# A change to a kernel

A Trainium2 kernel in raw Bass. Each change is traced through the code before it is run; then its result is given, and at the end why.

## The inputs

From the reference program:

~~~python
kernel_name = 'mk_pixart_resid_d2_seqx_r2_3b6e33'
~~~

The reference program's inputs, by name, type and shape:

~~~text
x: float32 [4, 2048, 512]
ctx_1024: float32 [4, 77, 512]
condB_tau: float32 [4]
fside_BxS2_0: float32 [4, 77]
L0_xcond_Wq: float32 [512, 512]
L0_xcond_bq: float32 [512]
L0_xcond_Wk: float32 [512, 512]
L0_xcond_bk: float32 [512]
L0_xcond_Wv: float32 [512, 512]
L0_xcond_bv: float32 [512]
L0_xcond_Wo: float32 [512, 512]
L0_xcond_bo: float32 [512]
L0_ffn_Win: float32 [512, 64]
L0_ffn_bin_: float32 [64]
L0_ffn_W1: float32 [64, 16]
L0_ffn_b1: float32 [64, 16]
L0_ffn_W2: float32 [64, 16]
L0_ffn_b2: float32 [64]
L0_ffn_Wout: float32 [64, 512]
L0_ffn_bout: float32 [512]
L1_xcond_Wq: float32 [512, 512]
L1_xcond_bq: float32 [512]
L1_xcond_Wk: float32 [512, 512]
L1_xcond_bk: float32 [512]
L1_xcond_Wv: float32 [512, 512]
L1_xcond_bv: float32 [512]
L1_xcond_Wo: float32 [512, 512]
L1_xcond_bo: float32 [512]
L1_ffn_ln_w: float32 [512]
L1_ffn_ln_b: float32 [512]
L1_ffn_Wqkv: float32 [1536, 512]
L1_ffn_Wout_l: float32 [512, 512]
L1_ffn_rt_q: float32 [1, 512]
L1_ffn_rt_kv: float32 [1, 512]
L1_ffn_gamma: float32 [512]
L1_ffn_Wq: float32 [512, 512]
L1_ffn_Wkv: float32 [1024, 512]
L1_ffn_Wout_h: float32 [512, 512]
L1_ffn_null_kv: float32 [2, 8, 64]
L1_ffn_null_q: float32 [512]
~~~

## The kernel

This version passes the check below. Parts that the changes do not touch are left out, as marked.

~~~python
import math
from collections import deque
from contextlib import ExitStack
import concourse.bass as bass
from concourse import mybir
ALU = mybir.AluOpType
ACT = mybir.ActivationFunctionType
X = mybir.AxisListType.X
F = mybir.dt.float32
I32 = mybir.dt.int32
B, S, D = 4, 2048, 512
NK = 77
NQ, NKV = 256, 512
NT = B * S // 128
NB = NT // 4
ITERS = 50
OFF3 = (0, 103, 205)
SEGS = ((0, 0, 0, 77, 0, 0), (0, 1, 0, 26, 77, 33),
        (1, 1, 26, 51, 0, 0), (1, 2, 0, 52, 51, 33),
        (2, 2, 52, 25, 1, 0), (2, 3, 0, 77, 26, 33))
LOGK = (math.log(NQ * 9.0 / 8.0), math.log(NKV * 9.0 / 8.0))
class Flow:
    def __init__(self, nc, stack):
        self.nc, self.stack = nc, stack
        self.sem, self.val, self.seen = {}, {}, {}
    def tick(self, ins, name, by=1):
        if name not in self.sem:
            self.sem[name] = self.stack.enter_context(self.nc.semaphore(name))
            self.val[name] = 0
        ins.then_inc(self.sem[name], by)
        self.val[name] += by
        return (name, self.val[name])
    def need(self, eng, *tokens):
        for t in tokens:
            if t is None:
                continue
            if isinstance(t, list):
                self.need(eng, *t)
                continue
            name, v = t
            key = (str(eng.engine), name)
            if self.seen.get(key, 0) < v:
                eng.wait_ge(self.sem[name], v)
                self.seen[key] = v
    def all(self):
        return list(self.val.items())
class Slots:
    def __init__(self, n):
        self.n, self.i, self.free = n, 0, [[] for _ in range(n)]
    def take(self):
        k = self.i % self.n
        self.i += 1
        toks, self.free[k] = self.free[k], None
        assert toks is not None, "taken before it was given back"
        return k, toks
    def give(self, k, *toks):
        self.free[k] = (self.free[k] or []) + list(toks)
class Later:
    def __init__(self):
        self.q = deque()
    def add(self, gen):
        self.q.append(gen)
        return gen
    def piece(self, n=1):
        for _ in range(n):
            while self.q:
                try:
                    next(self.q[0])
                    break
                except StopIteration:
                    self.q.popleft()
    def finish(self, gen):
        while gen in self.q:
            self.piece()
    def drain(self):
        while self.q:
            for _ in self.q[0]:
                pass
            self.q.popleft()
def last(ap, n):
    return ap.unsqueeze(2).broadcast_to([ap.shape[0], ap.shape[1], n])
def mid(ap, n):
    return ap.unsqueeze(1).broadcast_to([ap.shape[0], n, ap.shape[1]])
def build(nc, a, out, parts="ABC"):
    PE, V, A, G, SY = nc.tensor, nc.vector, nc.scalar, nc.gpsimd, nc.sync
    with ExitStack() as top:
        fl = Flow(nc, top)
        tick, need = fl.tick, fl.need
        def dram(name, shape):
            return nc.dram_tensor(name, shape, F, kind="Internal").ap()
# ... lines 91 to 95 left out
        def alloc(stack):
            return lambda name, shape, dt=F: stack.enter_context(nc.sbuf_tensor(name, shape, dt))
        def load(dst, src, name, eng=SY):
            return tick(eng.dma_start(dst, src), name, 16)
        sb = alloc(top)
        psS = top.enter_context(nc.psum_tensor("psS", [128, 4, 512], F))
        psT = top.enter_context(nc.psum_tensor("psT", [128, 2, 512], F))
        psM = top.enter_context(nc.psum_tensor("psM", [128, 2, 512], F))
        Ts, Ms = Slots(2), Slots(2)
# ... lines 105 to 108 left out
        cols = sb("cols", [128, 16])
# ... lines 110 to 122 left out
        xn = sb("xn", [128, 2, D])
        Xn = Slots(2)
        On = sb("On", [128, 2, D])
        Ons = Slots(2)
        OT = sb("OT", [128, 2, 4, 128])
        OTs = Slots(2)
        rc = sb("rc", [128, 2, 8])
        Rc = Slots(2)
        def ln_stats(tiles, ready):
            k, w = Ln.take()
            need(V, w)
            for t in range(4):
                need(V, ready(t))
                tok = tick(V.bn_stats(st[:, k, t, :], tiles(t)), "v.bnstats")
            yield
            need(V, tok)
            for t in range(4):
                tok = tick(V.bn_aggr(mv[:, k, t, :], st[:, k, t, :]), "v.bnaggr")
            need(V, tok)
            tok = tick(V.tensor_scalar(ve[:, k, :], mv[:, k, :, 1], 1e-5, None, ALU.add), "v.vareps")
            need(G, tok, t_mhalf)
            tok = tick(G.tensor_tensor(rs[:, k, :], ve[:, k, :], mhalf[:, 0:4], ALU.pow), "g.rstd")
            yield
            return k, tok
        def ln_apply(k, t, x, t_rs, t_x):
            kx, w = Xn.take()
            need(V, w, t_rs, t_x)
            tok = tick(V.tensor_scalar(xn[:, kx, :], x, mv[:, k, t, 0:1], rs[:, k, t:t + 1],
                                       ALU.subtract, ALU.mult), "v.lnapply")
            if t == 3:
                Ln.give(k, tok)
            return kx, tok
        def turn4(src, t_src, give, dst, w_dst, name):
            kt, w = Ts.take()
            need(PE, w, t_src, t_ident)
            for c in range(4):
                m = PE.transpose(psT[:, kt, 128 * c:128 * c + 128], src[:, 128 * c:128 * c + 128], ident[:, :])
            tok = tick(m, "pe." + name)
            give(tok)
            need(A, tok, w_dst)
            te = tick(A.copy(dst, psT[:, kt, :].rearrange("p (c n) -> p c n", c=4)), "a." + name)
            Ts.give(kt, te)
            return te
        def mms(outp, pairs, w):
            need(PE, w)
            for i, (l, r) in enumerate(pairs):
                m = PE.matmul(outp, l, r, start=(i == 0), stop=(i == len(pairs) - 1))
            return m
        with ExitStack() as pa:
            sb = alloc(pa)
            Wq = [sb(f"Wq{L}", [128, 4, D]) for L in (0, 1)]
            Wo = [sb(f"Wo{L}", [128, 4, D]) for L in (0, 1)]
            bq = sb("bq", [128, 2, 4])
            bo = [sb(f"bo{L}", [128, D]) for L in (0, 1)]
            cF = sb("cF", [128, D])
            rt = sb("rt", [128, 2, D])
            KT = [sb(f"KT{L}", [128, 4, B * NK]) for L in (0, 1)]
            KB = [[sb(f"KB{L}{s}", [128, 4, 4 * NK]) for s in (0, 1)] for L in (0, 1)]
            VB = [[sb(f"VB{L}{s}", [103, 4, 3, 66]) for s in (0, 1)] for L in (0, 1)]
            Win = sb("Win", [128, 4, 128])
            Wout = sb("Wout", [128, D])
            fcol = sb("fcol", [128, 32])
            dlt = sb("dlt", [128, B, NK])
            XB = sb("XB", [128, 4, 4, D])
            xT = sb("xT", [128, 2, 4, D])
            QT = sb("QT", [128, 2, 4, D])
            Sb = sb("Sb", [128, 2, 16 * NK])
            PT = sb("PT", [103, 12, 128])
            mx = sb("mx", [128, 2, 16])
            sT = sb("sT", [128, 2, D])
            hh = sb("hh", [128, 2, D])
            acc = sb("acc", [128, D])
            junk = sb("junk", [128, D])
            zx = sb("zx", [128, D])
            sx = sb("sx", [128, 6])
            vx = sb("vx", [128, NT])
            XTs, QTs, Ss, STs, Hs, SPs = Slots(2), Slots(2), Slots(2), Slots(2), Slots(2), Slots(4)
            free = {"acc": [], "PT": [], "x": {}}
            t_w = {}
            for L in (0, 1):
                load(Wq[L][:, :, :], a[f"wq{L}"], f"ld.w{L}")
                load(Wo[L][:, :, :], a[f"wo{L}"], f"ld.w{L}")
                t_w[L] = load(bo[L][:, :], a[f"bo{L}"], f"ld.w{L}")
            load(bq[:, :, :], a["bq"], "ld.small")
            load(dlt[:, :, :], a["delta"], "ld.small")
            load(rt[:, :, :], a["rt"], "ld.small")
            load(Win[:, :, :], a["win"], "ld.small")
            load(Wout[:, :], a["wout"], "ld.small")
            load(fcol[:, :], a["fcol"], "ld.small")
            load(cF[:, :], a["bout"], "ld.small")
            t_small = load(cols[:, :], a["cols"], "ld.small")
            xin = a["x"].rearrange("(n t p) d -> n p t d", t=4, p=128)
            def load_x(blk):
                need(SY, free["x"].get(blk - 4))
                return load(XB[:, blk % 4, :, :], xin[blk], f"ld.x{blk % 4}")
            t_x = {0: load_x(0), 1: load_x(1)}
            ctxT = XB[:, 2, :, 0:B * NK]
            wk = xT[:, 0, :, :]
            wv = xT[:, 1, :, :]
            stage = sb("vstage", [NK, 16, 33])
            cc = XB[:, 3, :, :]
            t_c = load(ctxT, a["ctxT"], "ld.ctx")
            load(cc[0:NK, 0, :], a["bv0"], "ld.ctx")
            load(cc[0:NK, 1, :], a["bv1"], "ld.ctx")
            t_c = load(cc[:, 2, 0:16], a["kcol"], "ld.ctx")
            kc = cc[:, 2, 0:16]
            t_zero = []
            for L in (0, 1):
                for s in (0, 1):
                    t_zero.append(tick(V.memset(KB[L][s][:, :, :], 0.0), "v.zero"))
                    t_zero.append(tick(V.memset(VB[L][s][:, :, :, :], 0.0), "v.zero"))
            t_one = tick(V.memset(stage[:, :, :], 1.0), "v.one")
            need(V, t_small, t_c)
            t_d = tick(V.tensor_scalar(dlt[:, :, :], dlt[:, :, :], 1.0 / math.sqrt(32.0), None, ALU.mult), "v.setup")
            t_t = tick(V.tensor_scalar(cc[:, 2, 16:20], kc[:, 8:12], 1.0 / math.sqrt(32.0), None, ALU.mult), "v.setup")
            tau = cc[:, 2, 16:20]
            b1e = cc[:, 2, 32:40]
            t_f = tick(V.scalar_tensor_tensor(b1e, fcol[:, 0:8], fcol[:, 24:25], fcol[:, 8:16],
                                              ALU.mult, ALU.add), "v.setup")
            need(V, t_f)
            t_f = tick(V.tensor_copy(fcol[:, 8:16], b1e), "v.setup")
            t_b = tick(V.tensor_copy(cc[0:64, 2, 128:256], fcol[0:64, 25:26].broadcast_to([64, 128])), "v.setup")
            km, w = Ms.take()
            need(PE, t_b, t_small)
            tok = tick(mms(psM[:, km, :], [(cc[0:64, 2, 128:256], Wout[0:64, :])], w), "pe.setup")
            need(V, tok)
            t_cF = tick(V.tensor_tensor(cF[:, :], psM[:, km, :], cF[:, :], ALU.add), "v.setup")
            Ms.give(km, t_cF)
            t_KT, t_V, f_k, f_v, f_stage = {}, {}, [], [], [t_one]
            for L in (0, 1):
                need(SY, f_k)
                t_wk = load(wk, a[f"wk{L}"], "ld.wk")
                need(SY, f_v)
                t_wv = load(wv, a[f"wv{L}"], "ld.wv")
                for c in range(4):
                    km, w = Ms.take()
                    need(PE, t_wk, t_c)
                    tok = tick(mms(psM[:, km, 0:B * NK], [(wk[:, k, 128 * c:128 * c + 128], ctxT[:, k, :])
                                                          for k in range(4)], w), "pe.setup")
                    need(V, tok, t_t)
                    for b in range(B):
                        tok2 = tick(V.tensor_scalar(KT[L][:, c, NK * b:NK * b + NK], psM[:, km, NK * b:NK * b + NK],
                                                    kc[:, 4 * L + c:4 * L + c + 1], tau[:, b:b + 1],
                                                    ALU.add, ALU.mult), "v.KT")
                    Ms.give(km, tok2)
                f_k = [tok]
                t_KT[L] = tok2
                for b in range(B):
                    km, w = Ms.take()
                    need(PE, t_wv)
                    tok = tick(mms(psM[0:NK, km, :], [(ctxT[:, k, NK * b:NK * b + NK], wv[:, k, :])
                                                      for k in range(4)], w), "pe.setup")
                    need(V, tok, f_stage)
                    tok2 = tick(V.tensor_tensor(stage[:, :, 0:32],
                                                psM[0:NK, km, :].rearrange("p (h d) -> p h d", h=16),
                                                cc[0:NK, L, :].rearrange("p (h d) -> p h d", h=16), ALU.add), "v.V")
                    Ms.give(km, tok2)
                    need(SY, tok2)
                    tok2 = tick(SY.dma_start(Vd[L, b].rearrange("h k e -> k h e"), stage[:, :, :]), "st.V", 16)
                    f_stage = [tok2]
                    need(V, tok2)
                    t_V[L] = tok2
                f_v = [tok]
            for i in (-2, -1):
                free["x"][i] = fl.all()
            for i in (0, 1):
                XTs.give(i, f_k + f_v)
            KVs = {0: Slots(2), 1: Slots(2)}
            kv = {}
            def load_kv(L, b):
                k, w = KVs[L].take()
                need(V, w, t_zero, t_KT[L])
                for i in range(4):
                    tk = tick(V.tensor_copy(KB[L][k][32 * i:32 * i + 32, :, NK * i:NK * i + NK],
                                            KT[L][32 * i:32 * i + 32, :, NK * b:NK * b + NK]), f"v.KB{L}")
                yield
                need(SY, w, t_zero, t_V[L])
                for c, i, k0, n, r0, c0 in SEGS:
                    tv = load(VB[L][k][r0:r0 + n, :, c, c0:c0 + 33],
                              Vd[L, b].rearrange("(g i) k e -> i k g e", i=4)[i, k0:k0 + n], f"ld.VB{L}")
                kv[L, b] = (k, tk, tv)
                yield
            class Blk:
                pass
            blks = {}
            def prep(blk, L, row, t_row, proj):
                bk = blks[blk]
                xb = XB[:, blk % 4, :, :]
                k, t_rs = yield from ln_stats(lambda t: xb[:, t, :], lambda t: bk.ready[t])
                kx, w = XTs.take()
                te = []
                ready = []
                for t in range(4):
                    kn, tn = ln_apply(k, t, xb[:, t, :], t_rs, bk.ready[t])
                    need(G, tn, t_row)
                    ready.append(tick(G.tensor_tensor(xb[:, t, :], xb[:, t, :], row, ALU.add), "g.bias"))
                    te.append(turn4(xn[:, kn, :], tn, lambda tok, kn=kn: Xn.give(kn, tok),
                                    xT[:, kx, :, 128 * t:128 * t + 128], w, "xT"))
                    yield
                bk.ready = ready
                yield from proj(bk, kx, te[-1])
            def qproj(L):
                def go(bk, kx, te):
                    kq, wq_ = QTs.take()
                    for c in range(4):
                        km, w = Ms.take()
                        need(PE, te, t_w[L])
                        tok = tick(mms(psM[:, km, :], [(Wq[L][:, k, 128 * c:128 * c + 128], xT[:, kx, k, :])
                                                       for k in range(4)], w), "pe.Q")
                        need(A, tok, wq_, t_small)
                        tq = tick(A.activation(QT[:, kq, c, :], psM[:, km, :], ACT.Identity, bias=bq[:, L, c:c + 1]), "a.Q")
                        Ms.give(km, tq)
                        yield
                    XTs.give(kx, tok)
                    bk.q = (kq, tq)
                return go
            def ffn(bk, kx, te):
                ks, w1 = STs.take()
                km, w = Ms.take()
                need(PE, te, t_small)
                tok = tick(mms(psM[:, km, :], [(Win[:, k, :], xT[:, kx, k, :]) for k in range(4)], w), "pe.win")
                XTs.give(kx, tok)
                need(A, tok, w1)
                ts = tick(A.copy(sT[:, ks, :], psM[:, km, :]), "a.sT")
                Ms.give(km, ts)
                yield
                need(A, ts, t_f)
                need(V, free["acc"])
                for j in range(8):
                    kh, w = Hs.take()
                    need(A, w)
                    th = tick(A.activation(hh[:, kh, :], sT[:, ks, :], ACT.Relu, bias=fcol[:, 8 + j:9 + j],
                                           scale=fcol[:, j:j + 1]), "a.relu")
                    need(V, th)
                    if j == 0:
                        ta = tick(V.tensor_scalar(acc[:, :], hh[:, kh, :], fcol[:, 16:17], None, ALU.mult), "v.acc")
                    else:
                        need(V, ta)
                        ta = tick(V.scalar_tensor_tensor(acc[:, :], hh[:, kh, :], fcol[:, 16 + j:17 + j], acc[:, :],
                                                         ALU.mult, ALU.add), "v.acc")
                    Hs.give(kh, ta)
                    if j % 2:
                        yield
                STs.give(ks, th)
                for t in range(4):
                    km, w = Ms.take()
                    need(PE, ta)
                    tok = tick(mms(psM[:, km, :], [(acc[:, 128 * t:128 * t + 128], Wout[:, :])], w), "pe.wout")
                    need(V, tok, bk.ready[t])
                    x = XB[:, bk.i % 4, t, :]
                    bk.ready[t] = tick(V.tensor_tensor(x, psM[:, km, :], x, ALU.add), "v.x")
                    Ms.give(km, bk.ready[t])
                    yield
                free["acc"] = [tok]
            class Tile:
                pass
            def scores(t):
                L, bk, b = t.L, t.bk, t.b
                if t.tl == 0:
                    need(PE, bk.q[1])
                kb, tk, tv = kv[L, b]
                t.s, w_s = Ss.take()
                kq = bk.q[0]
                for g in range(4):
                    kp, w = SPs.take()
                    need(PE, tk)
                    t.tq = tick(mms(psS[:, kp, 0:308], [(QT[:, kq, g, 128 * t.tl:128 * t.tl + 128],
                                                         KB[L][kb][:, g, :])], w), "pe.S")
                    need(V, t.tq, w_s, t_d)
                    tok = tick(V.tensor_tensor(Sb[:, t.s, 308 * g:308 * g + 308].rearrange("p (i k) -> p i k", i=4),
                                               psS[:, kp, 0:308].rearrange("p (i k) -> p i k", i=4),
                                               mid(dlt[:, b, :], 4), ALU.add), "v.Sadd")
                    SPs.give(kp, tok)
                if t.tl == 3:
                    QTs.give(kq, t.tq)
                sv = Sb[:, t.s, :].rearrange("p (h k) -> p h k", h=16)
                need(V, tok)
                tok = tick(V.tensor_reduce(mx[:, t.s, :], sv, X, ALU.max), "v.max")
                need(G, tok)
                t.sub = tick(G.tensor_tensor(sv, sv, last(mx[:, t.s, :], NK), ALU.subtract), "g.sub")
            def softexp(t):
                need(A, t.sub)
                t.exp = tick(A.activation(Sb[:, t.s, :], Sb[:, t.s, :], ACT.Exp), "a.exp")
            def ptrans(t, g):
                kt, w = Ts.take()
                need(PE, w, t.exp)
                for c in range(3):
                    o = 308 * g + OFF3[c]
                    m = PE.transpose(psT[0:103, kt, 128 * c:128 * c + 128], Sb[:, t.s, o:o + 103], ident[:, :])
                tok = tick(m, "pe.PT")
                if g == 3:
                    Ss.give(t.s, tok)
                need(A, tok, free["PT"])
                t.pt = tick(A.copy(PT[:, 3 * g:3 * g + 3, :],
                                   psT[0:103, kt, 0:384].rearrange("p (c n) -> p c n", c=3)), "a.PT")
                Ts.give(kt, t.pt)
            def pv(t):
                kb, tk, tv = kv[t.L, t.b]
                t.o, w_o = Ons.take()
                for hf in range(2):
                    km, w = Ms.take()
                    need(PE, w, t.pt, tv)
                    for j in range(2):
                        g = 2 * hf + j
                        for c in range(3):
                            o = 132 * j + 33 * c
                            m = PE.matmul(psM[:, km, o:o + 66], PT[:, 3 * g + c, :], VB[t.L][kb][:, g, c, :],
                                          start=(j == 0 and c == 0), stop=(j == 1 and c == 2), skip_group_check=True)
                    tok = tick(m, "pe.PV")
                    ov = psM[:, km, 0:264].rearrange("p (h e) -> p h e", e=33)
                    kr, wr = Rc.take()
                    need(V, tok, w_o, wr)
                    tr = tick(V.reciprocal(rc[:, kr, :], ov[:, :, 32]), "v.rc")
                    need(V, tr)
                    t.on = tick(V.tensor_tensor(On[:, t.o, 256 * hf:256 * hf + 256].rearrange("p (h d) -> p h d", h=8),
                                                ov[:, :, 0:32], last(rc[:, kr, :], 32), ALU.mult), "v.On")
                    Rc.give(kr, t.on)
                    Ms.give(km, t.on)
                free["PT"] = [tok]
                if t.lastkv:
                    KVs[t.L].give(kb, tok, t.tq)
            def otrans(t):
                t.ot, w = OTs.take()
                t.te = turn4(On[:, t.o, :], t.on, lambda tok: Ons.give(t.o, tok), OT[:, t.ot, :, :], w, "OT")
            def wo(t):
                km, w = Ms.take()
                need(PE, t.te, t_w[t.L])
                tok = tick(mms(psM[:, km, :], [(OT[:, t.ot, c, :], Wo[t.L][:, c, :]) for c in range(4)], w), "pe.Wo")
                OTs.give(t.ot, tok)
                bk = t.bk
                x = XB[:, bk.i % 4, t.tl, :]
                need(V, tok, bk.ready[t.tl])
                tx = tick(V.tensor_tensor(x, psM[:, km, :], x, ALU.add), "v.x")
                Ms.give(km, tx)
                if t.L == 0:
                    bk.new[t.tl] = tx
                    if t.tl == 3:
                        bk.ready = bk.new
                    return
                n = 4 * bk.i + t.tl
                need(SY, tx, x3_tok.get(n - 8))
                x3_tok[n] = tick(SY.dma_start(X3d[128 * n:128 * n + 128, :], x), f"st.x3{n % 8}", 16)
                need(V, tx, free.get("sx"))
                tok = tick(V.bn_stats(sx[:, :], x), "v.sx")
                need(V, tok)
                tok = tick(V.bn_aggr(mvx[:, n, :], sx[:, :]), "v.sx")
                need(V, tok)
                tok = tick(V.tensor_scalar(vx[:, n:n + 1], mvx[:, n, 1:2], 1e-5, None, ALU.add), "v.sx")
                free["sx"] = [tok]
                need(G, tok, t_mhalf)
                t.rx = tick(G.tensor_tensor(rsx[:, n:n + 1], vx[:, n:n + 1], mhalf[:, 0:1], ALU.pow), "g.rx")
            def route_scores(t):
                if t.L == 0:
                    return
                n = 4 * t.bk.i + t.tl
                x = XB[:, t.bk.i % 4, t.tl, :]
                need(V, t.rx, free.get("junk"))
                ts = tick(V.tensor_scalar(zx[:, :], x, mvx[:, n, 0:1], rsx[:, n:n + 1], ALU.subtract, ALU.mult), "v.s")
                for r in range(2):
                    need(V, ts)
                    ts = tick(V.tensor_tensor_reduce(junk[:, :], zx[:, :], rt[:, r, :], 1.0, 0.0, ALU.mult, ALU.add,
                                                     scol[:, r, n:n + 1]), "v.s")
                free["junk"] = [ts]
                s_tok[:] = [ts]
                free["x"].setdefault(t.bk.i, []).extend([x3_tok[n], ts])
            x3_tok = {}
            units = [(0, 0), (0, 1)]
            for i in range(NB):
                units.append((1, i))
                if i + 2 < NB:
                    units.append((0, i + 2))
            for i in range(NB):
                blks[i] = Blk()
                blks[i].i, blks[i].new = i, [None] * 4
            seq = []
            for L, i in units:
                for tl in range(4):
                    t = Tile()
                    t.L, t.bk, t.tl, t.b = L, blks[i], tl, i // 4
                    t.lastkv = tl == 3 and i % 4 == 3
                    seq.append(t)
            bg = Later()
            made = {}
            def queue_first(i):
                if i % 4 == 0:
                    bg.add(load_kv(0, i // 4))
                blks[i].ready = [t_x[i]] * 4
                if 2 <= i + 1 < NB:
                    t_x[i + 1] = load_x(i + 1)
                made[0, i] = bg.add(prep(i, 0, bo[0][:, :], t_w[0], qproj(0)))
            def queue_second(i):
                if i % 4 == 0:
                    bg.add(load_kv(1, i // 4))
                bg.add(prep(i, 0, cF[:, :], t_cF, ffn))
                made[1, i] = bg.add(prep(i, 1, bo[1][:, :], t_w[1], qproj(1)))
            queue_first(0)
            for n in range(len(seq) + 3):
                cur = seq[n] if n < len(seq) else None
                p1 = seq[n - 1] if 1 <= n <= len(seq) else None
                p2 = seq[n - 2] if 2 <= n < len(seq) + 2 else None
                if n >= 3:
                    route_scores(seq[n - 3])
                if cur is not None:
                    if cur.tl == 0:
                        bg.finish(made[cur.L, cur.bk.i])
                        if n // 4 + 1 < len(units) and units[n // 4 + 1][0] == 0:
                            queue_first(units[n // 4 + 1][1])
                    scores(cur)
                if p2 is not None:
                    otrans(p2)
                bg.piece()
                if p1 is not None:
                    ptrans(p1, 0)
                    ptrans(p1, 1)
                bg.piece()
                if p1 is not None:
                    ptrans(p1, 2)
                    ptrans(p1, 3)
                bg.piece()
                if p2 is not None:
                    wo(p2)
                    if p2.L == 0 and p2.tl == 3:
                        queue_second(p2.bk.i)
                bg.piece()
                if p1 is not None:
                    pv(p1)
                if cur is not None:
                    softexp(cur)
                bg.piece()
            bg.drain()
            done = fl.all()
        for e in (PE, V, A, G, SY):
            need(e, done)
        if "B" not in parts:
            return
        with ExitStack() as pb:
            sb = alloc(pb)
# ... lines 560 to 566 left out
            XL = sb("XL", [128, 13, D])
            xU = sb("xU", [128, 4, 576])
            QU = sb("QU", [128, 3, 4, D])
            KU = sb("KU", [128, 3, 4, 640])
            VU = sb("VU", [128, 12, 8, 65])
            Sw = sb("Sw", [128, 2, 2048])
            PU = sb("PU", [128, 16, 128])
# ... lines 574 to 583 left out
            QUs, KUs, VUs, Sws, SPs, Yos = Slots(3), Slots(3), Slots(12), Slots(2), Slots(2), Slots(2)
            free = {"PU": []}
            load(Wl[:, :, :], a["wqkv"], "ld.wl")
            load(lnwb[:, :], a["lnwb"], "ld.wl")
# ... lines 588 to 594 left out
            def load_xl(n):
                k = n % 13
                need(SY, xlfree.get(n - 13))
                xt[n] = load(XL[:, k, :], X3d[128 * n:128 * n + 128, :], f"ld.xl{k}")
            for n in range(8):
# ... lines 600 to 602 left out
            for k in range(4):
                tl_ = tick(V.tensor_copy(Sw[:, 0, 128 * k:128 * k + 128], lnwb[:, 4 + k:5 + k].broadcast_to([128, 128])), "v.setup2")
            km, w = Ms.take()
            need(PE, tl_, t_wl)
# ... lines 607 to 636 left out
            def prep_b(bi):
# ... lines 638 to 689 left out
                for j in range(5 if i == 3 else 4):
                    M = 128 if j < 4 else 64
# ... lines 692 to 735 left out
            def exp_b(t):
                need(A, t.sub)
                t.exp = tick(A.activation(Sw[:, t.s, :], Sw[:, t.s, :], ACT.Exp), "a.exp")
            def ptrans_b(t, q):
                kt, w = Ts.take()
                need(PE, w, t.exp)
                for c in range(4):
                    o = 512 * q + 128 * c
                    m = PE.transpose(psT[:, kt, 128 * c:128 * c + 128], Sw[:, t.s, o:o + 128], ident[:, :])
                tok = tick(m, "pe.PT")
                if q == 3:
                    Sws.give(t.s, tok)
                need(A, tok, free["PU"])
                t.pt = tick(A.copy(PU[:, 4 * q:4 * q + 4, :], psT[:, kt, :].rearrange("p (c n) -> p c n", c=4)), "a.PT")
                Ts.give(kt, t.pt)
# ... lines 751 to 995 left out
        with ExitStack() as pc:
# ... lines 997 to 1003 left out
            XH = sb("XH", [128, 6, D])
# ... lines 1005 to 1012 left out
            QH = sb("QH", [128, 2, 4, 256])
            KH = sb("KH", [128, 2, 4, 512])
            VH = sb("VH", [128, 2, 4, 8, 65])
            PH = sb("PH", [128, 3, D])
            PTH = sb("PTH", [128, 2, 4, 128])
# ... lines 1018 to 1040 left out
            def gather(dst, src, col, name):
                return tick(G.indirect_dma_start(dst, None, src, bass.IndirectOffsetOnAxis(col, 0)), name, 16)
# ... lines 1043 to 1124 left out
                    o["tv"] = tick(V.tensor_scalar(VH[:, k, j, :, 0:64], psM[:, km, :].rearrange("p (h d) -> p h d", h=8),
                                                   fg[:, k, 2 + j:3 + j], None, ALU.mult), "v.V")
# ... lines 1127 to 1129 left out
            def null_scores(b, qt):
                o = hb[b]
                kq, w_q = Qt.take()
                km, w = Ms.take()
                need(PE, o["tq"], t_wh)
                tok = tick(mms(psM[:, km, 0:8], [(QH[:, o["k"], c, 128 * qt:128 * qt + 128], nkb[:, c, :])
                                                 for c in range(4)], w), "pe.sn")
                need(V, tok, w_q)
                tsn = tick(V.tensor_copy(sn[:, kq, :], psM[:, km, 0:8]), "v.sn")
                Ms.give(km, tsn)
                return kq, tsn
# ... lines 1141 to 1168 left out
            def trans_c(t):
                kt, w = Ts.take()
                need(PE, w, t.exp)
                for c in range(4):
                    m = PE.transpose(psT[:, kt, 128 * c:128 * c + 128], PH[:, t.p, 128 * c:128 * c + 128], ident[:, :])
                tok = tick(m, "pe.PT")
                PHs.give(t.p, tok)
                t.pt, w = PTs.take()
                need(A, tok, w)
                t.tp = tick(A.copy(PTH[:, t.pt, :, :], psT[:, kt, :].rearrange("p (c n) -> p c n", c=4)), "a.PT")
                Ts.give(kt, t.tp)
# ... lines 1180 to 1273 left out
def wT(w, np):
    w = np.asarray(w)
    o, i = w.shape
    return np.ascontiguousarray(w.T.reshape(i // 128, 128, o).transpose(1, 0, 2))
def rows(v, np, n=128):
    return np.ascontiguousarray(np.broadcast_to(np.asarray(v)[None], (n, v.shape[0])))
# ... lines 1280 to 1284 left out
    for L in (0, 1):
# ... lines 1286 to 1291 left out
    kc = np.zeros((128, 16), np.float32)
# ... lines 1293 to 1312 left out
    cols = np.zeros((128, 16), np.float32)
# ... lines 1314 to 1340 left out
def kernel(**inputs):
    import numpy as np
    import concourse.bacc as bacc
    from concourse.bass_utils import run_bass_kernel_spmd as run
    nc = bacc.Bacc("TRN2", target_bir_lowering=False, num_devices=1)
    arrays = {"in_" + k: v for k, v in layout(inputs, np).items()}
    args = {k[3:]: nc.dram_tensor(k, v.shape, mybir.dt.from_np(v.dtype), kind="ExternalInput").ap()
            for k, v in arrays.items()}
    out = nc.dram_tensor("out_0", (B * S, D), F, kind="ExternalOutput").ap()
    build(nc, args, out)
    r = run(nc, [arrays], core_ids=[0])
    return r.results[0]["out_0"].reshape(B, S, D)
~~~

## The check

Each version is built for the chip and then run in the instruction-level simulator with its race detector on. The run must end, and the outputs must be finite and agree with the reference within bounds. A version can fail by a data race, a semaphore race, a deadlock, NaN or inf, wrong values, a read of memory that it has not written, or a refusal by the build. The simulator fills memory that was never written with NaN and refuses most reads of bytes that still belong to an earlier tile.

## Change 1, to the kernel above

~~~diff
--- before.py
+++ after.py
@@ -190,6 +190,7 @@
             PT = sb("PT", [103, 12, 128])
             mx = sb("mx", [128, 2, 16])
             sT = sb("sT", [128, 2, D])
+            stage = sb("vstage", [NK, 16, 33])
             hh = sb("hh", [128, 2, D])
             acc = sb("acc", [128, D])
             junk = sb("junk", [128, D])
@@ -198,65 +199,56 @@
             vx = sb("vx", [128, NT])
             XTs, QTs, Ss, STs, Hs, SPs = Slots(2), Slots(2), Slots(2), Slots(2), Slots(2), Slots(4)
             free = {"acc": [], "PT": [], "x": {}}
-            t_w = {}
-            for L in (0, 1):
-                load(Wq[L][:, :, :], a[f"wq{L}"], f"ld.w{L}")
-                load(Wo[L][:, :, :], a[f"wo{L}"], f"ld.w{L}")
-                t_w[L] = load(bo[L][:, :], a[f"bo{L}"], f"ld.w{L}")
-            load(bq[:, :, :], a["bq"], "ld.small")
-            load(dlt[:, :, :], a["delta"], "ld.small")
-            load(rt[:, :, :], a["rt"], "ld.small")
-            load(Win[:, :, :], a["win"], "ld.small")
-            load(Wout[:, :], a["wout"], "ld.small")
-            load(fcol[:, :], a["fcol"], "ld.small")
-            load(cF[:, :], a["bout"], "ld.small")
-            t_small = load(cols[:, :], a["cols"], "ld.small")
+            ctxT = sb("ctxT", [128, 4, B * NK])
+            kc = sb("kc", [128, 16])
+            b2t = sb("b2t", [64, 128])
+            t_c = load(ctxT[:, :, :], a["ctxT"], "ld.ctx")
+            t_c = load(kc[:, :], a["kcol"], "ld.ctx")
+            t_c = load(hh[0:NK, 0, :], a["bv0"], "ld.ctx")
+            t_c = load(hh[0:NK, 1, :], a["bv1"], "ld.ctx")
+            t_wk, t_wv, t_w, t_x = {}, {}, {}, {}
             xin = a["x"].rearrange("(n t p) d -> n p t d", t=4, p=128)
             def load_x(blk):
                 need(SY, free["x"].get(blk - 4))
                 return load(XB[:, blk % 4, :, :], xin[blk], f"ld.x{blk % 4}")
-            t_x = {0: load_x(0), 1: load_x(1)}
-            ctxT = XB[:, 2, :, 0:B * NK]
-            wk = xT[:, 0, :, :]
-            wv = xT[:, 1, :, :]
-            stage = sb("vstage", [NK, 16, 33])
-            cc = XB[:, 3, :, :]
-            t_c = load(ctxT, a["ctxT"], "ld.ctx")
-            load(cc[0:NK, 0, :], a["bv0"], "ld.ctx")
-            load(cc[0:NK, 1, :], a["bv1"], "ld.ctx")
-            t_c = load(cc[:, 2, 0:16], a["kcol"], "ld.ctx")
-            kc = cc[:, 2, 0:16]
+            wk, wv = XB[:, 2, :, :], XB[:, 3, :, :]
+            def load_wkv(L, w_k, w_v):
+                need(A, w_k)
+                t_wk[L] = load(wk, a[f"wk{L}"], "ld.wk", A)
+                need(A, w_v)
+                t_wv[L] = load(wv, a[f"wv{L}"], "ld.wv", A)
+            load_wkv(0, [], [])
+            t_x[0] = load_x(0)
+            load(bq[:, :, :], a["bq"], "ld.small")
+            load(fcol[:, :], a["fcol"], "ld.small")
+            load(Wout[:, :], a["wout"], "ld.small")
+            load(cF[:, :], a["bout"], "ld.small")
+            load(dlt[:, :, :], a["delta"], "ld.small")
+            t_small = load(cols[:, :], a["cols"], "ld.small")
+            load(bo[0][:, :], a["bo0"], "ld.w0")
+            load(Wq[0][:, :, :], a["wq0"], "ld.w0")
+            t_w[0] = load(Wo[0][:, :, :], a["wo0"], "ld.w0")
+            t_x[1] = load_x(1)
+            load(Win[:, :, :], a["win"], "ld.w1")
+            load(rt[:, :, :], a["rt"], "ld.w1")
+            load(bo[1][:, :], a["bo1"], "ld.w1")
+            load(Wq[1][:, :, :], a["wq1"], "ld.w1")
+            t_w[1] = load(Wo[1][:, :, :], a["wo1"], "ld.w1")
             t_zero = []
             for L in (0, 1):
-                for s in (0, 1):
-                    t_zero.append(tick(V.memset(KB[L][s][:, :, :], 0.0), "v.zero"))
-                    t_zero.append(tick(V.memset(VB[L][s][:, :, :, :], 0.0), "v.zero"))
+                for k in (0, 1):
+                    tick(V.memset(KB[L][k][:, :, :], 0.0), "v.zero")
+                    t_zero = tick(V.memset(VB[L][k][:, :, :, :], 0.0), "v.zero")
             t_one = tick(V.memset(stage[:, :, :], 1.0), "v.one")
-            need(V, t_small, t_c)
-            t_d = tick(V.tensor_scalar(dlt[:, :, :], dlt[:, :, :], 1.0 / math.sqrt(32.0), None, ALU.mult), "v.setup")
-            t_t = tick(V.tensor_scalar(cc[:, 2, 16:20], kc[:, 8:12], 1.0 / math.sqrt(32.0), None, ALU.mult), "v.setup")
-            tau = cc[:, 2, 16:20]
-            b1e = cc[:, 2, 32:40]
-            t_f = tick(V.scalar_tensor_tensor(b1e, fcol[:, 0:8], fcol[:, 24:25], fcol[:, 8:16],
-                                              ALU.mult, ALU.add), "v.setup")
-            need(V, t_f)
-            t_f = tick(V.tensor_copy(fcol[:, 8:16], b1e), "v.setup")
-            t_b = tick(V.tensor_copy(cc[0:64, 2, 128:256], fcol[0:64, 25:26].broadcast_to([64, 128])), "v.setup")
-            km, w = Ms.take()
-            need(PE, t_b, t_small)
-            tok = tick(mms(psM[:, km, :], [(cc[0:64, 2, 128:256], Wout[0:64, :])], w), "pe.setup")
-            need(V, tok)
-            t_cF = tick(V.tensor_tensor(cF[:, :], psM[:, km, :], cF[:, :], ALU.add), "v.setup")
-            Ms.give(km, t_cF)
-            t_KT, t_V, f_k, f_v, f_stage = {}, {}, [], [], [t_one]
-            for L in (0, 1):
-                need(SY, f_k)
-                t_wk = load(wk, a[f"wk{L}"], "ld.wk")
-                need(SY, f_v)
-                t_wv = load(wv, a[f"wv{L}"], "ld.wv")
+            need(V, t_c)
+            t_t = tick(V.tensor_scalar(kc[:, 12:16], kc[:, 8:12], 1.0 / math.sqrt(32.0), None, ALU.mult), "v.setup")
+            tau = kc[:, 12:16]
+            t_KT, t_V = {}, {}
+            f_kv = {"stage": [t_one]}
+            def setup_kv(L):
                 for c in range(4):
                     km, w = Ms.take()
-                    need(PE, t_wk, t_c)
+                    need(PE, t_wk[L], t_c)
                     tok = tick(mms(psM[:, km, 0:B * NK], [(wk[:, k, 128 * c:128 * c + 128], ctxT[:, k, :])
                                                           for k in range(4)], w), "pe.setup")
                     need(V, tok, t_t)
@@ -265,28 +257,43 @@
                                                     kc[:, 4 * L + c:4 * L + c + 1], tau[:, b:b + 1],
                                                     ALU.add, ALU.mult), "v.KT")
                     Ms.give(km, tok2)
-                f_k = [tok]
+                    yield
+                f_kv["k"] = tok
                 t_KT[L] = tok2
                 for b in range(B):
                     km, w = Ms.take()
-                    need(PE, t_wv)
+                    need(PE, t_wv[L])
                     tok = tick(mms(psM[0:NK, km, :], [(ctxT[:, k, NK * b:NK * b + NK], wv[:, k, :])
                                                       for k in range(4)], w), "pe.setup")
-                    need(V, tok, f_stage)
+                    need(V, tok, f_kv["stage"])
                     tok2 = tick(V.tensor_tensor(stage[:, :, 0:32],
                                                 psM[0:NK, km, :].rearrange("p (h d) -> p h d", h=16),
-                                                cc[0:NK, L, :].rearrange("p (h d) -> p h d", h=16), ALU.add), "v.V")
+                                                hh[0:NK, L, :].rearrange("p (h d) -> p h d", h=16), ALU.add), "v.V")
                     Ms.give(km, tok2)
                     need(SY, tok2)
                     tok2 = tick(SY.dma_start(Vd[L, b].rearrange("h k e -> k h e"), stage[:, :, :]), "st.V", 16)
-                    f_stage = [tok2]
-                    need(V, tok2)
+                    f_kv["stage"] = [tok2]
                     t_V[L] = tok2
-                f_v = [tok]
-            for i in (-2, -1):
-                free["x"][i] = fl.all()
-            for i in (0, 1):
-                XTs.give(i, f_k + f_v)
+                    yield
+                f_kv["v"] = tok
+            def setup_rest():
+                need(V, t_small)
+                tok = tick(V.scalar_tensor_tensor(fcol[:, 8:16], fcol[:, 0:8], fcol[:, 24:25], fcol[:, 8:16],
+                                                  ALU.mult, ALU.add), "v.setup")
+                tok = tick(V.tensor_copy(b2t[:, :], fcol[0:64, 25:26].broadcast_to([64, 128])), "v.setup")
+                km, w = Ms.take()
+                need(PE, tok, t_small)
+                tok = tick(mms(psM[:, km, :], [(b2t[:, :], Wout[0:64, :])], w), "pe.setup")
+                need(V, tok)
+                tok = tick(V.tensor_tensor(cF[:, :], psM[:, km, :], cF[:, :], ALU.add), "v.setup")
+                Ms.give(km, tok)
+                return tok
+            need(V, t_small)
+            t_d = tick(V.tensor_scalar(dlt[:, :, :], dlt[:, :, :], 1.0 / math.sqrt(32.0), None, ALU.mult), "v.setup")
+            for _ in setup_kv(0):
+                pass
+            load_wkv(1, [f_kv["k"]], [f_kv["v"]])
+            t_f = t_cF = setup_rest()
             KVs = {0: Slots(2), 1: Slots(2)}
             kv = {}
             def load_kv(L, b):
@@ -310,17 +317,23 @@
                 xb = XB[:, blk % 4, :, :]
                 k, t_rs = yield from ln_stats(lambda t: xb[:, t, :], lambda t: bk.ready[t])
                 kx, w = XTs.take()
-                te = []
                 ready = []
-                for t in range(4):
+                def ln(t):
                     kn, tn = ln_apply(k, t, xb[:, t, :], t_rs, bk.ready[t])
                     need(G, tn, t_row)
                     ready.append(tick(G.tensor_tensor(xb[:, t, :], xb[:, t, :], row, ALU.add), "g.bias"))
-                    te.append(turn4(xn[:, kn, :], tn, lambda tok, kn=kn: Xn.give(kn, tok),
-                                    xT[:, kx, :, 128 * t:128 * t + 128], w, "xT"))
+                    return kn, tn
+                nxt = ln(0)
+                yield
+                for t in range(4):
+                    kn, tn = nxt
+                    nxt = ln(t + 1) if t < 3 else None
+                    te = turn4(xn[:, kn, :], tn, lambda tok, kn=kn: Xn.give(kn, tok),
+                               xT[:, kx, :, 128 * t:128 * t + 128], w, "xT")
                     yield
                 bk.ready = ready
-                yield from proj(bk, kx, te[-1])
+                yield
+                yield from proj(bk, kx, te)
             def qproj(L):
                 def go(bk, kx, te):
                     kq, wq_ = QTs.take()
@@ -364,6 +377,7 @@
                     if j % 2:
                         yield
                 STs.give(ks, th)
+                yield
                 for t in range(4):
                     km, w = Ms.take()
                     need(PE, ta)
@@ -376,14 +390,16 @@
                 free["acc"] = [tok]
             class Tile:
                 pass
-            def scores(t):
+            def scores(t, gs):
                 L, bk, b = t.L, t.bk, t.b
                 if t.tl == 0:
                     need(PE, bk.q[1])
                 kb, tk, tv = kv[L, b]
-                t.s, w_s = Ss.take()
+                if gs[0] == 0:
+                    t.s, t.ws = Ss.take()
+                w_s = t.ws
                 kq = bk.q[0]
-                for g in range(4):
+                for g in gs:
                     kp, w = SPs.take()
                     need(PE, tk)
                     t.tq = tick(mms(psS[:, kp, 0:308], [(QT[:, kq, g, 128 * t.tl:128 * t.tl + 128],
@@ -393,6 +409,8 @@
                                                psS[:, kp, 0:308].rearrange("p (i k) -> p i k", i=4),
                                                mid(dlt[:, b, :], 4), ALU.add), "v.Sadd")
                     SPs.give(kp, tok)
+                if gs[-1] != 3:
+                    return
                 if t.tl == 3:
                     QTs.give(kq, t.tq)
                 sv = Sb[:, t.s, :].rearrange("p (h k) -> p h k", h=16)
@@ -416,38 +434,47 @@
                 t.pt = tick(A.copy(PT[:, 3 * g:3 * g + 3, :],
                                    psT[0:103, kt, 0:384].rearrange("p (c n) -> p c n", c=3)), "a.PT")
                 Ts.give(kt, t.pt)
-            def pv(t):
+            def pv(t, hf):
                 kb, tk, tv = kv[t.L, t.b]
-                t.o, w_o = Ons.take()
-                for hf in range(2):
-                    km, w = Ms.take()
-                    need(PE, w, t.pt, tv)
-                    for j in range(2):
-                        g = 2 * hf + j
-                        for c in range(3):
-                            o = 132 * j + 33 * c
-                            m = PE.matmul(psM[:, km, o:o + 66], PT[:, 3 * g + c, :], VB[t.L][kb][:, g, c, :],
-                                          start=(j == 0 and c == 0), stop=(j == 1 and c == 2), skip_group_check=True)
-                    tok = tick(m, "pe.PV")
-                    ov = psM[:, km, 0:264].rearrange("p (h e) -> p h e", e=33)
-                    kr, wr = Rc.take()
-                    need(V, tok, w_o, wr)
-                    tr = tick(V.reciprocal(rc[:, kr, :], ov[:, :, 32]), "v.rc")
-                    need(V, tr)
-                    t.on = tick(V.tensor_tensor(On[:, t.o, 256 * hf:256 * hf + 256].rearrange("p (h d) -> p h d", h=8),
-                                                ov[:, :, 0:32], last(rc[:, kr, :], 32), ALU.mult), "v.On")
-                    Rc.give(kr, t.on)
-                    Ms.give(km, t.on)
+                if hf == 0:
+                    t.o, t.wo_ = Ons.take()
+                w_o = t.wo_
+                km, w = Ms.take()
+                need(PE, w, t.pt, tv)
+                for j in range(2):
+                    g = 2 * hf + j
+                    for c in range(3):
+                        o = 132 * j + 33 * c
+                        m = PE.matmul(psM[:, km, o:o + 66], PT[:, 3 * g + c, :], VB[t.L][kb][:, g, c, :],
+                                      start=(j == 0 and c == 0), stop=(j == 1 and c == 2), skip_group_check=True)
+                tok = tick(m, "pe.PV")
+                ov = psM[:, km, 0:264].rearrange("p (h e) -> p h e", e=33)
+                kr, wr = Rc.take()
+                need(V, tok, w_o, wr)
+                tr = tick(V.reciprocal(rc[:, kr, :], ov[:, :, 32]), "v.rc")
+                need(V, tr)
+                t.on = tick(V.tensor_tensor(On[:, t.o, 256 * hf:256 * hf + 256].rearrange("p (h d) -> p h d", h=8),
+                                            ov[:, :, 0:32], last(rc[:, kr, :], 32), ALU.mult), "v.On")
+                Rc.give(kr, t.on)
+                Ms.give(km, t.on)
+                if hf == 0:
+                    return
                 free["PT"] = [tok]
                 if t.lastkv:
                     KVs[t.L].give(kb, tok, t.tq)
             def otrans(t):
                 t.ot, w = OTs.take()
                 t.te = turn4(On[:, t.o, :], t.on, lambda tok: Ons.give(t.o, tok), OT[:, t.ot, :, :], w, "OT")
-            def wo(t):
-                km, w = Ms.take()
-                need(PE, t.te, t_w[t.L])
-                tok = tick(mms(psM[:, km, :], [(OT[:, t.ot, c, :], Wo[t.L][:, c, :]) for c in range(4)], w), "pe.Wo")
+            def wo(t, part):
+                if part == 0:
+                    t.km, w = Ms.take()
+                    need(PE, w, t.te, t_w[t.L])
+                km = t.km
+                for c in (2 * part, 2 * part + 1):
+                    m = PE.matmul(psM[:, km, :], OT[:, t.ot, c, :], Wo[t.L][:, c, :], start=(c == 0), stop=(c == 3))
+                if part == 0:
+                    return
+                tok = tick(m, "pe.Wo")
                 OTs.give(t.ot, tok)
                 bk = t.bk
                 x = XB[:, bk.i % 4, t.tl, :]
@@ -507,7 +534,7 @@
                 if i % 4 == 0:
                     bg.add(load_kv(0, i // 4))
                 blks[i].ready = [t_x[i]] * 4
-                if 2 <= i + 1 < NB:
+                if 3 <= i + 1 < NB:
                     t_x[i + 1] = load_x(i + 1)
                 made[0, i] = bg.add(prep(i, 0, bo[0][:, :], t_w[0], qproj(0)))
             def queue_second(i):
@@ -516,6 +543,15 @@
                 bg.add(prep(i, 0, cF[:, :], t_cF, ffn))
                 made[1, i] = bg.add(prep(i, 1, bo[1][:, :], t_w[1], qproj(1)))
             queue_first(0)
+            bg.finish(made[0, 0])
+            bg.add(setup_kv(1))
+            def free_wkv():
+                free["x"][-2], free["x"][-1] = [f_kv["k"]], [f_kv["v"]]
+                t_x[2] = load_x(2)
+                Hs.give(0, *f_kv["stage"])
+                Hs.give(1, *f_kv["stage"])
+                yield
+            bg.add(free_wkv())
             for n in range(len(seq) + 3):
                 cur = seq[n] if n < len(seq) else None
                 p1 = seq[n - 1] if 1 <= n <= len(seq) else None
@@ -527,27 +563,39 @@
                         bg.finish(made[cur.L, cur.bk.i])
                         if n // 4 + 1 < len(units) and units[n // 4 + 1][0] == 0:
                             queue_first(units[n // 4 + 1][1])
-                    scores(cur)
+                    scores(cur, (0,))
                 if p2 is not None:
                     otrans(p2)
-                bg.piece()
+                if cur is not None:
+                    scores(cur, (1,))
                 if p1 is not None:
                     ptrans(p1, 0)
+                if cur is not None:
+                    scores(cur, (2,))
+                if p1 is not None:
                     ptrans(p1, 1)
+                if cur is not None:
+                    scores(cur, (3,))
                 bg.piece()
                 if p1 is not None:
                     ptrans(p1, 2)
+                bg.piece()
+                if p1 is not None:
                     ptrans(p1, 3)
-                bg.piece()
                 if p2 is not None:
-                    wo(p2)
+                    wo(p2, 0)
+                    wo(p2, 1)
                     if p2.L == 0 and p2.tl == 3:
                         queue_second(p2.bk.i)
                 bg.piece()
                 if p1 is not None:
-                    pv(p1)
+                    pv(p1, 0)
+                bg.piece()
+                if p1 is not None:
+                    pv(p1, 1)
                 if cur is not None:
                     softexp(cur)
+                bg.piece()
                 bg.piece()
             bg.drain()
             done = fl.all()
~~~

### Trace

1. The diff, in order.
- `stage` moves up. `ctxT` [128,4,308], `kc` [128,16] and `b2t` [64,128] are new SBUF tensors.
- The context loads go first, with `bv0`/`bv1` into `hh`. `wk`/`wv` now lie in XB slots 2 and 3 and are loaded from A.
- The `ld.small` list shrinks. `Win` and `rt` move to semaphore `ld.w1`.
- The setup becomes `setup_kv(L)` and `setup_rest()`. The `fl.all()` gates and the `XTs.give` calls go away.
- `prep` looks one `ln` ahead, and `ffn` gains a yield.
- `scores`, `pv` and `wo` are cut into parts. `load_x(2)` moves to `free_wkv`, and the main loop is interleaved anew.

2. Space. The phase A tensors, in bytes per partition:
- Wq and Wo 32768, bq 32, bo 4096, cF 2048, rt 4096.
- KT 9856, KB 19712, VB 12672, Win and Wout 4096, fcol 128, dlt 1232.
- XB 32768, xT 16384, QT 16384, Sb 9856, PT 6144, mx 128.
- sT 4096, stage 2112, hh 4096, acc/junk/zx 6144, sx 24, vx 256.
- New: 4928 + 64 + 512 = 5504.

These sum to 194632. The outer `xn`, `On`, `OT` add 12288, and `rc` and `cols` add 128, giving 207048. The usable space is about 208 KiB, so about 5,800 remain for the tensors of the omitted lines (`ident` is 512 if it is [128,128] fp32). The total cannot be formed; nothing printed exceeds the limit.

3. First loads. Does a partial wait on a shared semaphore occur? `ld.ctx` has four loads and the only token kept is 64. `ld.small` has six and `t_small` is 96. `ld.w0` has three, token 48. `ld.w1` has five, token 80. Each wait is for the full sum, so no increment is ambiguous. `ld.wk` has 16, then 32; the second load is issued after `need(A, w_k)`, a PE token whose matmuls waited for 16. `ld.wv` goes the same way.

4. `kc` and `hh`. `tau = kc[:, 12:16]` is written by V after `need(V, t_c)`, and the KT ops wait `t_t`. `hh[0:NK, L, :]` is read by V after `ld.ctx` 64. The relu must not overwrite it before layer 1's V setup. `free_wkv` gives both Hs slots the last `st.V` token (128). That DMA was issued after `v.V`, so the A write follows the reads. The first Hs.take is in `ffn` of block 0, queued at the end of iteration n=5, after `free_wkv` has run. Closed.

5. `stage` and `st.V`. `need(V, tok2)` after the store is gone, but `need(V, tok, f_kv["stage"])` precedes the next write, and SY issues each store only after that V op. So stores never overlap each other, and `load_kv(0,0)` waits for 64 on SY before any layer 1 store is issued. No ambiguity.

6. XB slots 2 and 3. Queue after `bg.finish(made[0, 0])`: `setup_kv(1)`, `free_wkv`, then `prep(1)`. At n=4 `bg.finish(made[0,1])` forces all three. `load_x(2)` then waits `f_kv["k"]`, the last layer 1 use of `wk`. At n=8 `queue_first(2)` finds `t_x[2]` and loads x 3 with `free["x"][-1]`, the last use of `wv`. At n=16 `load_x(4)` reads `free["x"][0]`, filled by route_scores up to n=14. The slots are ordered.

7. `setup_rest`. The in-place `scalar_tensor_tensor` reads and writes the same elements of `fcol[:, 8:16]`. The copy to `b2t` reads column 25, which is not written. PE waits for the copy, and `t_f = t_cF` is a later `v.setup` value, so A's wait covers the earlier op on V's FIFO queue. `b2t` and `Wout[0:64]` both start at partition 0, K=64. Legal.

8. `prep` lookahead. Xn has two slots: ln(0) takes 0, ln(1) takes 1, turn4(0) gives 0, ln(2) takes 0, ln(3) takes 1 after turn4(1). No assertion. XTs starts with empty lists, and `xT` no longer holds weights, so removing the gives costs nothing.

9. Split parts. `scores(cur,(0,))` at n takes the Sb slot of tile n-2, given in `ptrans(p1,3)` of iteration n-1. `wo` parts 0 and 1 are adjacent, so its psM slot is not taken by others; c=0 starts, c=3 stops. `pv` takes and gives a psM slot per half, and `t.wo_` carries the On wait. Every wait names a token emitted earlier, so no cycle can form.

10. The moved tensors `Win` and `rt`: who waits for `ld.w1`? `rt` is read on V in `route_scores`, after `t.rx`, which follows G, V and the layer 1 `wo`, where PE waited `t_w[1]`. Ordered.

`Win` is read in `ffn`: `need(PE, te, t_small)`, then `mms(psM..., [(Win[:, k, :], xT...)])`. That line is untouched. `t_small` is now `ld.small` 96 and no longer contains `Win`, which is the first of the five `ld.w1` loads. Does PE meet `ld.w1` earlier some other way?

11. Uses of `t_w[1]`: `prep(i, 1, bo[1], t_w[1], qproj(1))` and `wo` of layer 1. `queue_second(0)` queues `load_kv(1,0)`, then the `ffn` prep with `t_cF`, and only then the layer 1 prep. Layer 1 scores of block 0 begin at n=8, after all of these. So the first `ffn` comes before any wait on `ld.w1`. `te` is an A copy after PE transposes of `xn`; its chain reaches `ld.x0`, `ld.w0`, `ld.small`, `ld.ctx`, `ld.wk`/`ld.wv`, `st.V` and `ld.VB0`, none of them `ld.w1`.

12. Could later SY transfers order it? `t_x[1]` and the V stores are issued on SY after or near these loads, and their tokens reach PE. But the Trainium skill's "DMA: Bandwidth & Descriptors" states that completion is not FIFO per issuing engine: only the full count, not a partial one, shows a DMA's data has landed. Issue order alone thus does not show that `Win` has landed, and the old `fl.all()` gate on `load_x` is removed too. The write of `Win` and the PE read are unordered.

13. Weighing. The riskiest moves (slots 2/3, `hh`, `stage`) are closed by explicit tokens. The missing wait for `Win` is present on every schedule. With typical timing the load lands long before block 0's `ffn`, so values would likely be right, while a detector of unordered accesses should name DMA write against matmul read. The remaining doubts are how the detector treats transfers on one queue, and the unseen outer tensors. The forecast is a data race on `Win`.

Verdict before the run: it fails with a data race (chance of passing: 14 in 100).

### Result

The version failed with a data race.

~~~text
RaceCondition: Single-core race (core 0)
READ(Win) without proper synchronization with prior op WRITE(Win) that updates ld.w1 to 16, but this READ only waited on ld.w1 >= 0. The prior op is SDMA packets on HWDGE queue of SP (qSPDynamicHW) engines 0,1,2,3,4,5,6,7,8,9,10,11,12,13,14,15 (#16 on engine 0).
Prior Instruction I-68 :  SP DMACopy out=[dt.float32@Win_set:[[512, 128], [1, 512]]] in=[dt.float32@in_win_set:[[512, 128], [1, 512]]] queue=qSPDynamicHW mode=Copy oob_is_err=True cce_op=AluOpType.bypass single_packet=False ant_dge_precooked=True  update:S[ld.w1]+=16
Current Instruction I-1111 :  PE Matmult out=[dt.float32@psM_set:[[1024, 128], [1, 512]]] in=[dt.float32@xT_set:[[4096, 128], [1, 512]], dt.float32@Win_set:[[512, 128], [1, 128]]] start_tensor_calc=True stop_tensor_calc=False tile_size=(128, 128) tile_position=(0, 0) 
~~~

## Trying a fix

Steps 10 to 12 found this fault: the message's `READ(Win)` is the `ffn` matmul on PE, I-1111, and its `ld.w1 >= 0` is the missing wait. I-68 is the `Win` load, which raises `ld.w1` to 16. The matmul has to wait for `t_w[1]`, the full 80.

~~~diff
--- before.py
+++ after.py
@@ -353,5 +353,5 @@
                 ks, w1 = STs.take()
                 km, w = Ms.take()
-                need(PE, te, t_small)
+                need(PE, te, t_small, t_w[1])
                 tok = tick(mms(psM[:, km, :], [(Win[:, k, :], xT[:, kx, k, :]) for k in range(4)], w), "pe.win")
                 XTs.give(kx, tok)
~~~

All five `ld.w1` loads are issued before any `ffn`, so a wait for 80 covers `Win` whichever transfer lands first. SY issues them without waiting on the `ffn`, so no cycle forms. `rt` stays ordered through the layer 1 `wo`. No tensor or slot count changes. What remains is a second fault that the race report hid; the weight, `hh` and `stage` reuse was recounted and each has a token. Chance of passing: 88 in 100.

The patched version passed the check.

The pass confirms that the `ld.w1` wait orders the `Win` read, and the detector reported no other race in the simulated run; it was not run on a chip. The patch cures the fault. It gives up the overlap of the first `ffn` with the loads of `rt`, `bo[1]`, `Wq[1]` and `Wo[1]`. A semaphore of its own for `Win`, or its return to `ld.small`, would keep that overlap; neither was run.

## Why change 1 failed

The Trainium skill's "DMA: Bandwidth & Descriptors" decides it: a DMA's completion semaphore at its full count shows that its data has landed, and issue order does not. Before the change `Win` was loaded under `ld.small` ahead of `cols`, so `t_small` covered it. On a chip the matmul could read `Win` before it has landed, since nothing in the code forbids it.

The trace in hindsight. Steps 10 to 12 decided it, and their conclusion holds.

The doubt in step 13 about transfers on one queue is settled for this pair: the checker reports it. Step 2 left the total open because allocations are left out; the failing version reached the simulator, so it fits. Step 10 closed `rt` by the chain PE, V, G, V. In the patched version PE already waits for `ld.w1` 80 at the first `ffn`, ahead of that chain, and the run passed.

To carry over. When a load is moved to another semaphore, list every later reader and writer of that tensor and check that its wait token, or a chain before it, includes the new semaphore at the full count; an unchanged `need` line may no longer cover it.
